# A change to a kernel

A Trainium2 kernel in raw Bass. Each change is traced through the code before it is run; then its result is given, and at the end why.

## The inputs

The reference program's inputs, by name, type and shape:

~~~text
x: float32 [6250, 256]
src: int32 [200000]
dst: int32 [200000]
edge_attr_128: float32 [200000, 128]
node_vec1: float32 [6250, 1]
node_vec1_n2: float32 [6250, 1]
L0_gnn_z_in: float32 [512, 256]
L0_gnn_z_out: float32 [512, 256]
L0_gnn_W_cent: float32 [1, 256]
L0_gnn_b_cent: float32 [256]
L0_gnn_W_vor: float32 [1, 256]
L0_gnn_b_vor: float32 [256]
L0_gnn_W_sum: float32 [128, 256]
L0_gnn_b_sum: float32 [256]
L0_ffn_router_w: float32 [8, 256]
L0_ffn_w1: float32 [8, 256, 256]
L0_ffn_b1: float32 [8, 256]
L0_ffn_w2: float32 [8, 256, 256]
L0_ffn_b2: float32 [8, 256]
L1_gnn_Wq: float32 [256, 256]
L1_gnn_bq: float32 [256]
L1_gnn_Wk: float32 [256, 256]
L1_gnn_bk: float32 [256]
L1_gnn_Wv: float32 [256, 256]
L1_gnn_bv: float32 [256]
L1_gnn_Wo: float32 [256, 256]
L1_gnn_bo: float32 [256]
L1_ffn_Wr: float32 [256, 8]
L1_ffn_br: float32 [8]
L1_ffn_W1: float32 [8, 256, 512]
L1_ffn_b1: float32 [8, 512]
L1_ffn_W2: float32 [8, 512, 256]
L1_ffn_b2: float32 [8, 256]
L1_ffn_gamma: float32 [256]
L1_ffn_beta: float32 [256]
~~~

## The kernel

This version passes the check below. Parts that the changes do not touch are left out, as marked.

~~~python
from contextlib import ExitStack
import concourse.bass as bass
from concourse import mybir
F32 = mybir.dt.float32
BF16 = mybir.dt.bfloat16
I32 = mybir.dt.int32
U32 = mybir.dt.uint32
ALU = mybir.AluOpType
ACT = mybir.ActivationFunctionType
AX = mybir.AxisListType
P = 128
N = 6250
E = 200000
D = 256
FE = 128
NB = -(-N // P)
LASTP = N - (NB - 1) * P
CB = 7
NC = NB // CB
CN = CB * P
HEADS = 8
HD = D // HEADS
KW = 2 * D
VW = D + HEADS
SW = D + 2 * HEADS
BIG = 1.0e30
NE = 8
DEG = 511
F2 = 512
EPS = 1e-5
LP = 125
EC = E // LP
KC = 2048
KEYS = P * KC
NODE0 = 1000
SPARE = NB * P
PADBIT = 13
DUMMY = ((SPARE + NODE0) << 18) | (1 << PADBIT)
GB = 8
NP1 = 3
EDGE_CUT = (0, 253, 760, 1600)
PART_COLS = (248, 496, 824)
PART_START = (0, 248, 744)
PART_BITS = (8, 9, 10)
PART_KEYS = (0, P << 8, (P << 8) + (P << 9))
L1 = sum(PART_COLS)
LM = max(PART_COLS)
B1 = L1 // GB
RING1 = 4
RING_OH = 10
HI = 50
# ... lines 52 to 58 stand in the diff
ROWS = P * RP
RB = 4
SB = RB * S
B2 = RP // RB
RINGQ = 2
RINGS = 4
PAIR = 2
B2G = -(-B2 // PAIR)
RINGK = 4
BEHIND = 2
AHEAD = 6
STROWS = ROWS + P + 1
QROWS = ROWS + NB * P
PADS = 3
class Steps:
    def __init__(self, eng, sem):
        self.eng, self.sem, self.n = eng, sem, 0
    def add(self, ins):
        ins.then_inc(self.sem, 1)
        self.n += 1
    def wait(self):
        self.eng.wait_ge(self.sem, self.n)
    def then(self, ins):
        self.add(ins)
        self.wait()
    def enter(self, i, per):
        self.start, self.base = self.n, i * per
        self.per = per
class Mem:
    pass
def allocate(nc, ctx):
    m = Mem()
    def sb(name, shape, dt=F32):
        return ctx.enter_context(nc.sbuf_tensor(name, shape, dt))
    m.sem = lambda name: ctx.enter_context(nc.semaphore(name))
    m.sort_sems = [m.sem(name) for name in ("sort_steps", "sort_turned", "sort_halves")]
    m.gathered = [m.sem(f"rows_gathered{r}") for r in range(2 * RING1)]
    m.bank = [ctx.enter_context(nc.psum_tensor(f"bank{k}", [P, 512], F32)) for k in range(8)]
    m.iota = sb("iota", [P, P])
    m.pidx = sb("pidx", [P, 1])
    m.ident = sb("ident", [P, P])
# ... lines 100 to 106 stand in the diff
    m.lastpos = sb("lastpos", [P, NP1, NB], I32)
    m.haspart = sb("haspart", [P, NP1, NB])
    m.lastrow = sb("lastrow", [P, NB], I32)
    m.firstrow = sb("firstrow", [P, NB], I32)
    m.zidx = sb("zidx", [P, 2, NB], I32)
    m.idx2 = sb("idx2", [P, L2], I32)
    m.padneg = sb("padneg", [P, L2])
    m.goes = sb("goes", [P, RP])
    m.reset = sb("reset", [P, RP])
    m.last2 = sb("last2", [P, 3])
    m.q0idx = sb("q0idx", [P, 1], I32)
    m.big = sb("big", [P, 47552])
    return m
def cut(region, at, *dims, dt=None):
    size = 1
    for d in dims:
        size *= d
    words = size // 2 if dt == BF16 else size
    v = region[:, at:at + words]
    assert at + words <= region.shape[1], (at, words, region.shape)
    if dt is not None:
        v = v.bitcast(dt)
    names = "abcd"[:len(dims)]
    if len(dims) > 1:
        v = v.rearrange(f"p ({' '.join(names)}) -> p {' '.join(names)}", **{n: d for n, d in zip(names, dims)})
    return v, at + words
class SortPlan:
    def __init__(self, bufs, bits, places, before=None):
        self.bits, self.width = bits, 1 << bits
        self.base, self.turn0, self.half0 = (before.done, before.turn_done, before.half_done) if before else (0, 0, 0)
        self.bufs = [x[:, 0:self.width] for x in bufs]
        self.places = places
        self.bw = min(512, self.width // 2)
        self.banks = self.width // self.bw
        self.in_rows = bits * (bits + 1) // 2
        self.final = 1 + self.in_rows + sum(2 + bits + j for j in range(7))
        self.done = self.base + self.final
# ... lines 144 to 155 left out
def sort_vector(dve, v, plan, flip, half, s_step, s_turn, s_half, copies):
# ... lines 157 to 167 left out
    def step(d, mirrored):
        dve.wait_ge(s_step, plan.base + n)
# ... lines 170 to 191 left out
    for j in range(7):
        dve.wait_ge(s_step, plan.base + n)
# ... lines 194 to 198 left out
        to = plan.buf(n + 1)
# ... lines 200 to 218 left out
        to = plan.buf(n + 1)
# ... lines 220 to 240 left out
def sort_tensor_steps(pe, m, plan, s_step, s_turn):
    bank, per = plan.places, plan.bw // P
    for j in range(7):
        yield plan.flipped(j)
        x = plan.buf(plan.flipped(j))
        pe.wait_ge(s_step, plan.base + plan.flipped(j))
# ... lines 247 to 252 left out
        pe.wait_ge(s_step, plan.base + plan.turned(j))
# ... lines 254 to 269 left out
def layout_first(m):
    z = Mem()
    at = 0
    z.x, at = cut(m.big, at, KC)
    z.y, at = cut(m.big, at, KC)
    z.half, at = cut(m.big, at, 1024)
    z.src, at = cut(m.big, at, EC, dt=I32)
    z.dst, at = cut(m.big, at, EC, dt=I32)
    z.eid, at = cut(m.big, at, EC, dt=I32)
    z.t1, at = cut(m.big, at, LM + 1, dt=I32)
    z.idx1, at = cut(m.big, at, L1, dt=I32)
    z.goes1, at = cut(m.big, at, L1)
    z.last1, at = cut(m.big, at, NP1, 3)
    z.prev1, at = cut(m.big, at, 1, dt=I32)
    z.pint, at = cut(m.big, at, 1, dt=I32)
    z.bits, at = cut(m.big, at, 8, dt=I32)
    z.rows, at = cut(m.big, at, RING1, GB, FE)
    z.zeros, at = cut(m.big, at, 1024)
    z.iota_jt, at = cut(m.big, at, P, GB, dt=BF16)
    z.zb, at = cut(m.big, at, P, dt=BF16)
    z.nlo, at = cut(m.big, at, EC, dt=BF16)
    z.nhi, at = cut(m.big, at, EC, dt=BF16)
    z.onehots = []
    for r in range(RING_OH - 2):
        q, at = onehot_layout(m, at)
# ... lines 295 to 299 left out
    z.saved, at = cut(m.big, at, NP1 - 1, FE)
    z.hist, at = cut(m.big, at, NP1 + 1, P)
    z.cum, at = cut(m.big, at, NP1 + 1, P)
    z.nrow, at = cut(m.big, at, P)
    z.nrow_i, at = cut(m.big, at, P, dt=I32)
    z.ends, at = cut(m.big, at, NP1 + 1)
    z.offs, at = cut(m.big, at, NP1 + 1)
    z.table, at = cut(m.big, at, NP1 + 1, P, dt=I32)
    z.trash, at = cut(m.big, at, 2, P, dt=I32)
    z.node, at = cut(m.big, at, NB)
    z.turned, at = cut(m.big, at, 2 * NP1 + 3, 64)
    z.tmp, at = cut(m.big, at, 2, NB)
    z.padk, at = cut(m.big, at, NB, dt=I32)
    z.t2, at = cut(m.big, at, L2 + 1, dt=I32)
    z.prev2, at = cut(m.big, at, 1, dt=I32)
    z.rown, at = cut(m.big, at, RP)
    z.rowi, at = cut(m.big, at, RP, dt=I32)
    z.tails = []
    for _part in range(NP1):
        q, at = tail_layout(m, at, FE)
        z.tails.append(q)
# ... lines 321 to 324 left out
    q.lo, at = cut(m.big, at, P, GB, dt=BF16)
    q.hi, at = cut(m.big, at, HI, GB, dt=BF16)
# ... lines 327 to 335 left out
    at, n = PART_START[part], PART_COLS[part]
# ... lines 337 to 341 left out
    st.add(v.tensor_scalar(z.last1[:, part, 0:2], keys[:, n - 1:n + 1], float(-NODE0), None, ALU.add))
    st.then(v.tensor_scalar(z.last1[:, part, 2:3], z.prev1, float(-NODE0), None, ALU.add))
def store_keys(q, t, plan, part, s_keys):
    keys = t["keys1"][PART_KEYS[part]:PART_KEYS[part] + (P << PART_BITS[part])]
    q.dma_start(keys.rearrange("(p k) -> p k", p=P), plan.buf(plan.final).bitcast(I32)).then_inc(s_keys, 16)
def load_places(q, t, z, part, s_loaded):
    at, n = PART_KEYS[part], PART_COLS[part]
    q.dma_start(z.t1[:, 0:n + 1], bass.AP(tensor=t["keys1"].tensor, offset=at, ap=[[n, P], [1, n + 1]])).then_inc(s_loaded, 16)
    q.dma_start(z.prev1[1:P, :], bass.AP(tensor=t["keys1"].tensor, offset=at + n - 1, ap=[[n, P - 1], [1, 1]]),
                allow_slow_non_contiguous=True).then_inc(s_loaded, 16)
def sort_plans(z, bank):
    plans = []
    for bits in PART_BITS:
        plans.append(SortPlan((z.x, z.y), bits, bank[0:2], plans[-1] if plans else None))
    return plans, SortPlan((z.x, z.y), 11, bank[0:2] + bank[4:6], plans[-1])
def sort_edges_by_source(nc, m, t, w, z, f):
    sem = m.sem
    (plan, *_later), _all = sort_plans(z, m.bank)
    s_pc, s_cst = sem("const_steps"), sem("consts_ready")
    s_set, s_in, s_in2, s_dve = sem("index_tiles_set"), sem("sources_loaded"), sem("destinations_loaded"), sem("key_steps")
    s_step, s_turn, s_half = m.sort_sems
    s_keys, s_t1 = sem("keys1_stored"), sem("keys1_loaded")
    with nc.Block() as block:
        @block.gpsimd
        def _(pool):
            st = Steps(pool, s_pc)
            st.add(pool.iota(z.eid, [[1, EC]], base=0, channel_multiplier=EC))
            st.add(pool.iota(z.pint, [[0, 1]], base=0, channel_multiplier=1))
            st.add(pool.memset(m.ident[:, :], 0.0))
            st.add(pool.memset(m.ones[:, :], 1.0))
            st.wait()
            pool.affine_select(out=m.ident[:, :], in_=m.ident[:, :], compare_op=ALU.not_equal, fill=1.0,
                               base=0, pattern=[[-1, P]], channel_multiplier=1).then_inc(s_cst, 1)
            st.add(pool.affine_select(out=m.above[:, :], in_=m.ones[:, :], compare_op=ALU.is_gt, fill=0.0,
# ... lines 376 to 382 stand in the diff
            st.add(pool.iota(z.node, [[P, NB]], base=0, channel_multiplier=1, allow_small_or_imprecise_dtypes=True))
# ... lines 384 to 390 stand in the diff
                st.add(pool.tensor_copy(z.iota_jt[:, :, k], m.iota[:, :]))
            st.wait()
        @block.sync
        def _(sp):
            sp.wait_ge(s_set, 1)
            sp.dma_start(z.src[0:LP, :], w["src"].rearrange("(p k) -> p k", p=LP)).then_inc(s_in, 16)
            sp.wait_ge(s_set, 2)
            sp.dma_start(z.dst[0:LP, :], w["dst"].rearrange("(p k) -> p k", p=LP)).then_inc(s_in2, 16)
            sp.wait_ge(s_step, plan.done)
            store_keys(sp, t, plan, 0, s_keys)
            sp.wait_ge(s_keys, 16)
            load_places(sp, t, z, 0, s_t1)
            sp.wait_ge(s_in2, 16)
        @block.vector
        def _(dve):
            v = nc.vector
            st = Steps(dve, s_dve)
            v.memset(z.src, -1).then_inc(s_set, 1)
            v.memset(z.dst, -1).then_inc(s_set, 1)
            st.add(v.memset(z.prev1, 0))
            st.add(v.memset(plan.buf(0).bitcast(I32), DUMMY))
            dve.wait_ge(s_pc, 2)
            for j in range(8):
                st.add(v.tensor_scalar(z.bits[:, j:j + 1], z.pint, j, 1, ALU.logical_shift_right, ALU.bitwise_and))
            st.wait()
            st.then(v.tensor_copy(m.flip[:, :], z.bits))
            st.then(v.tensor_scalar(m.flip[:, :], m.flip[:, :], -2.0, 1.0, ALU.mult, ALU.add))
            st.then(v.tensor_copy(z.half[:, 0:8], m.flip[:, :]))
            st.add(v.tensor_tensor(m.flip[:, 0:7], z.half[:, 0:7], z.half[:, 1:8], ALU.mult))
            st.add(v.tensor_copy(m.flip[:, 7:8], z.half[:, 0:1]))
            dve.wait_ge(s_in, 16)
            make_keys(v, st, z, 0)
            for _cost in sort_vector(dve, v, plan, m.flip, z.half, s_step, s_turn, s_half, False):
# ... lines 424 to 437 left out
    q.cont, at = cut(m.big, at, 1)
    q.same, at = cut(m.big, at, 1)
    q.rep, at = cut(m.big, at, 1)
    q.look, at = cut(m.big, at, 1, dt=I32)
    q.row_i, at = cut(m.big, at, 1, dt=I32)
    q.row_f, at = cut(m.big, at, 1)
    q.to, at = cut(m.big, at, 1)
    q.to_i, at = cut(m.big, at, 1, dt=I32)
    q.eq, at = cut(m.big, at, P)
    q.main, at = cut(m.big, at, width)
    return q, at
def tail_groups(dve, v, st, q, last, bank, s_need, s_turned, s_look, done=0):
# ... lines 450 to 453 left out
    st.then(v.scalar_tensor_tensor(out=q.rep, in0=q.same, scalar=0.5, in1=q.cont, op0=ALU.is_lt, op1=ALU.mult))
# ... lines 455 to 458 left out
def tail_places(dve, v, st, q, trash):
    st.then(v.tensor_copy(q.row_f, q.row_i))
    st.then(v.tensor_scalar(q.row_f, q.row_f, trash, None, ALU.subtract))
    st.then(v.tensor_tensor(q.row_f, q.row_f, q.rep, ALU.mult))
    st.then(v.tensor_tensor(q.to, q.row_f, trash, ALU.add))
    st.then(v.tensor_copy(q.to_i, q.to))
def attribute_sums(nc, block, m, t, w, z, f):
# ... lines 466 to 472 left out
    s_tab, s_tabst = sem("tables_ready"), sem("tables_stored")
    s_step, s_turn, s_half = m.sort_sems
    s_key, s_keys, s_t2 = sem("keys2_ready"), sem("keys2_stored"), sem("keys2_loaded")
    s_zero, s_trash = sem("query_rows_zeroed"), sem("spare_rows_zeroed")
    s_copied = sem("sums_copied")
    s_lkey, s_lkeys, s_lt1, s_late = sem("late_keys_ready"), sem("late_keys_stored"), sem("late_keys_loaded"), sem("late_places_ready")
    s_need, s_turned, s_look = sem("tail_nodes_ready"), sem("tail_nodes_turned"), sem("tail_look_ready")
    s_found, s_eq, s_prod = sem("tail_rows_found"), sem("tail_groups_ready"), sem("tail_products")
    s_main, s_fix, s_fixed = sem("tail_rows_loaded"), sem("tail_rows_ready"), sem("tail_rows_stored")
    f.sums_fixed, f.queries_zeroed = s_fixed, s_zero
    HB, GH = EC // GB, GB // 2
    @block.gpsimd
    def _(pool):
        for b in range(B1):
            r = b % RING1
            if b * GB in PART_START[1:]:
                pool.wait_ge(s_late, PART_START.index(b * GB))
            if b >= RING1:
                pool.wait_ge(s_st[r], 16 * (b // RING1))
                pool.wait_ge(s_scan, GB * (b - RING1 + 1))
            for k in range(GB):
                c = b * GB + k
                pool.indirect_dma_start(out=z.rows[:, r, k, :], out_offset=None, in_=w["edge_attr_128"][:, :],
                                        in_offset=bass.IndirectOffsetOnAxis(ap=z.idx1[:, c:c + 1], axis=0)
                                        ).then_inc(s_g[r], 16)
        pool.wait_ge(s_tabst, 32 * (NP1 + 1))
        for h, q in enumerate(z.tails):
            pool.wait_ge(s_look, h + 1)
            pool.indirect_dma_start(out=q.row_i, out_offset=None, in_=t["lastpos"][h][:, :],
                                    in_offset=bass.IndirectOffsetOnAxis(ap=q.look, axis=0)).then_inc(s_found, 16)
        pool.wait_ge(s_key, 1)
        gather_degrees(pool, m, w, f, 0, range(0, 4))
        pool.wait_ge(s_found, 16 * NP1)
        for r in range(RING1):
            pool.wait_ge(s_st[r], 16 * (B1 // RING1))
        pool.wait_ge(s_trash, 32)
# ... lines 509 to 524 stand in the diff
            sp.wait_ge(s_lkey, h)
            store_keys(sp, t, later[h - 1], h, s_lkeys)
            sp.wait_ge(s_lkeys, 16 * h)
            load_places(sp, t, z, h, s_lt1)
# ... lines 529 to 535 stand in the diff
        sp.dma_start(z.t2, bass.AP(tensor=t["keys2"].tensor, offset=0, ap=[[L2, P], [1, L2 + 1]])).then_inc(s_t2, 16)
        sp.dma_start(z.prev2[1:P, :], bass.AP(tensor=t["keys2"].tensor, offset=L2 - 1, ap=[[L2, P - 1], [1, 1]]),
                     allow_slow_non_contiguous=True).then_inc(s_t2, 16)
        sp.wait_ge(s_tabst, 32 * (NP1 + 1))
        sp.wait_ge(s_trash, 32)
    def count(dve, v, u):
        k, b = u // HB, u % HB
        r, col = u % RING_OH, slice(b * GB, (b + 1) * GB)
        if u >= RING_OH:
            dve.wait_ge(s_ohfree, u - RING_OH + 1)
        v.tensor_tensor(z.onehots[r].lo, z.iota_jt, z.nlo[:, col].unsqueeze(1).to_broadcast([P, P, GB]), ALU.is_equal)
        v.tensor_tensor(z.onehots[r].hi, z.iota_jt[:, 0:HI, :], z.nhi[:, col].unsqueeze(1).to_broadcast([P, HI, GB]),
                        ALU.is_equal).then_inc(s_oh, 1)
    def shadow(dve, v, st):
        def codes(index):
            for lo in range(0, EC, 800):
                part = slice(lo, lo + 800)
                st.then(v.tensor_scalar(z.t1[:, 0:800], index[:, part], 127, None, ALU.bitwise_and))
                st.then(v.tensor_copy(z.nlo[:, part], z.t1[:, 0:800]))
                yield 1.5
                st.then(v.tensor_scalar(z.t1[:, 0:800], index[:, part], 7, None, ALU.arith_shift_right))
                st.then(v.tensor_copy(z.nhi[:, part], z.t1[:, 0:800]))
                yield 1.5
        yield from codes(z.src)
        counted = 0
        for h in range(1, NP1):
            late = later[h - 1]
            if h > 1:
                dve.wait_ge(s_lkeys, 16 * (h - 1))
            st.then(v.memset(late.buf(0).bitcast(I32), DUMMY))
            make_keys(v, st, z, h)
            yield 4.0
            for n, cost in enumerate(sort_vector(dve, v, late, m.flip, z.half, s_step, s_turn, s_half, True)):
                yield cost
# ... lines 570 to 599 left out
        for k in range(NP1):
            st.add(v.tensor_tensor_scan(z.cum[0:64, k], z.hist[0:64, k], z.zeros[0:64, 0:P], 0.0, ALU.add, ALU.add))
# ... lines 602 to 604 left out
        st.then(v.tensor_tensor_scan(z.cum[0:64, NP1], z.nrow[0:64, :], z.zeros[0:64, 0:P], 0.0, ALU.add, ALU.add))
# ... lines 606 to 613 left out
        st.then(v.tensor_scalar(z.table[0:64], z.cum[0:64], -1.0, 0.0, ALU.add, ALU.max))
        for k in range(1, NP1):
            ins = v.tensor_scalar(z.table[0:64, k], z.table[0:64, k], float(P * PART_START[k]), None, ALU.add)
# ... lines 617 to 636 left out
        st.add(v.scalar_tensor_tensor(out=pad, in0=rows, scalar=float(S), in1=deg, op0=ALU.mult, op1=ALU.subtract))
        st.then(v.tensor_tensor(cumr, cumr, rows, ALU.subtract))
        yield 2.5
        st.then(v.scalar_tensor_tensor(out=gap, in0=z.node, scalar=float(ROWS), in1=cumr, op0=ALU.add, op1=ALU.subtract))
        st.then(v.scalar_tensor_tensor(out=rows, in0=rows, scalar=0.5, in1=gap, op0=ALU.is_lt, op1=ALU.mult))
        st.then(v.tensor_tensor(m.firstrow[:, :], cumr, rows, ALU.add))
        st.then(v.tensor_scalar(gap, z.node, float(-SPARE), None, ALU.add))
# ... lines 644 to 654 left out
        for k in range(PADS):
            st.then(v.scalar_tensor_tensor(out=cum, in0=pad, scalar=float(k) + 0.5, in1=gap, op0=ALU.is_gt, op1=ALU.mult))
            st.then(v.tensor_scalar(z.padk, cum, float(SPARE + NODE0), None, ALU.add))
# ... lines 658 to 660 left out
        for n, cost in enumerate(sort_vector(dve, v, plan, m.flip, z.half, s_step, s_turn, s_half, True)):
# ... lines 662 to 675 left out
        st.add(v.tensor_scalar(m.q0idx[:, :], z.rown[:, 0:1], float(-NODE0), float(SPARE - 1), ALU.add, ALU.min))
# ... lines 677 to 686 left out
        for h, q in enumerate(z.tails):
# ... lines 688 to 691 left out
    def _(dve):
        v = nc.vector
        scan, st = Steps(dve, s_scan), Steps(dve, s_dve)
        work = shadow(dve, v, st)
        spent = 0.0
        def sum_of(k):
            return bank[2 + k // GH][:, (k % GH) * FE:(k % GH + 1) * FE]
        def spend(until, spent):
            while spent < until:
                cost = next(work, None)
                if cost is None:
                    return until
                if cost == TURN:
                    return spent
                spent += cost
            return spent
        spent = spend(8.0, spent)
        for b in range(B1):
            r = b % RING1
            dve.wait_ge(s_g[r], 16 * GB * (b // RING1 + 1))
            for k in range(GB):
                c = b * GB + k
                if b and k % GH == 0:
                    dve.wait_ge(s_copied, 2 * (b - 1) + k // GH + 1)
                own = sum_of(k)
                if c in PART_START[1:]:
                    st.then(v.tensor_copy(z.saved[:, PART_START.index(c) - 1], sum_of(GB - 1)))
                if c in PART_START:
                    scan.then(v.tensor_copy(own, z.rows[:, r, k, :]))
                    continue
                scan.then(v.scalar_tensor_tensor(out=own, in0=sum_of((k - 1) % GB), scalar=z.goes1[:, c:c + 1],
                                                 in1=z.rows[:, r, k, :], op0=ALU.mult, op1=ALU.add))
            spent = spend(8.0 + 7.95 * (b + 1), spent)
# ... lines 725 to 732 stand in the diff
            v.tensor_tensor(q.main, q.main, bank[7][:, h * P:(h + 1) * P], ALU.add).then_inc(s_fix, 1)
    @block.tensor
    def _(pe):
        pe.matmul(bank[4][:, :P], lhsT=z.zb, rhs=z.zb, start=True, stop=True, skip_group_check=True)
        pe.matmul(bank[4][:, P:2 * P], lhsT=z.zb, rhs=z.zb, start=True, stop=True, skip_group_check=True)
        pe.matmul(bank[5][:, :P], lhsT=z.zb, rhs=z.zb, start=True, stop=True, skip_group_check=True)
        def add_counts(first, until):
            for u in range(first, until):
                r, k = u % RING_OH, u // HB
                pe.wait_ge(s_oh, u + 1)
                for j in range(GB):
                    part = sum(u * GB + j >= cut for cut in EDGE_CUT[1:NP1]) if k == 0 else 0
                    mm = pe.matmul(bank[4 + k][:, part * 64:part * 64 + HI], lhsT=z.onehots[r].lo[:, :, j],
                                   rhs=z.onehots[r].hi[:, :, j], start=False, stop=True, skip_group_check=True)
                mm.then_inc(s_ohfree, 1)
            return until
        counted = 0
        for h in range(1, NP1):
            more = 0
            for _turn in sort_tensor_steps(pe, m, later[h - 1], s_step, s_turn):
                counted = add_counts(counted, counted + more)
                more = COUNTS_PER_TURN[h - 1]
            counted = add_counts(counted, counted + more)
        add_counts(counted, 2 * HB)
        pe.wait_ge(s_ohfree, 2 * HB)
        pe.transpose(bank[7][:, 0:64], m.ones[0:64, :], m.ident[0:64, 0:64]).then_inc(s_hist, 1)
        pe.wait_ge(s_pre, 1)
        for k in range(NP1):
            tr = pe.transpose(bank[6][0:64, (1 + k) * P:(2 + k) * P], z.turned[:, k], m.ident[:, :])
        tr.then_inc(s_offs, 1)
        pe.wait_ge(s_pre, 2)
        pe.matmul(bank[6][0:64, 0:NP1 + 1], lhsT=m.above[0:64, 0:64], rhs=z.ends[0:64, :], start=True, stop=True,
                  skip_group_check=True).then_inc(s_offs, 1)
        pe.wait_ge(s_pre, 3)
        for k, x in enumerate((*(z.cum[0:64, i] for i in range(NP1 + 1)), z.nrow[0:64, :])):
# ... lines 768 to 770 left out
        for h, q in enumerate(z.tails):
# ... lines 772 to 776 left out
        for h, q in enumerate(z.tails):
# ... lines 778 to 780 left out
    def _(act):
        into = [t["sums"][P * at:P * (at + n), :].rearrange("(p k) f -> p k f", p=P) for at, n in zip(PART_START, PART_COLS)]
        qz = t["qrow"][0:ROWS, :].rearrange("(p k) d -> p (k d)", p=P)
        for b in range(B1):
# ... lines 785 to 793 left out
            if b < B2:
                act.dma_start(qz[:, b * 1024:(b + 1) * 1024], z.zeros).then_inc(s_zero, 16)
        act.wait_ge(s_zero, 16 * B2)
def gather_degrees(pool, m, w, f, c, which):
    for i in which:
        k, b = i // CB, i % CB
        table, z = ((w["L0_gnn_z_in"], f.zin), (w["L0_gnn_z_out"], f.zout))[k]
        pool.indirect_dma_start(out=z[:, b, :], out_offset=None, in_=table[:, :],
                                in_offset=bass.IndirectOffsetOnAxis(ap=m.zidx[:, k, c * CB + b:c * CB + b + 1], axis=0)
                                ).then_inc(f.degrees, 16)
def put(dma, sem, amount=16):
    dma.then_inc(sem, amount)
def row_norm(dve, act_sem, back_sem, st, v, m, x, out, stats, mv, rstd, want_act, want_back):
# ... lines 807 to 809 left out
    st.add(v.tensor_copy(rstd[:, 0, 0:1], stats[:, 0, 0:1]))
    for b in range(CB):
        ins = v.bn_aggr(mv[:, b, :], stats[:, b, :])
    ins.then_inc(act_sem, 1)
    dve.wait_ge(back_sem, want_back)
    st.then(v.reciprocal(rstd[:, 1, :], rstd[:, 0, :]))
    for b in range(CB):
        st.add(v.tensor_scalar(out[:, b, :], x[:, b, :], mv[:, b, 0:1], rstd[:, 1, b:b + 1], ALU.subtract, ALU.mult))
# ... lines 818 to 826 left out
    at = m.big.shape[1] - NODE_WORDS
    f.w1, at = cut(m.big, at, 2, NE, D)
    f.w2, at = cut(m.big, at, 2, NE, D)
    f.wqkv, at = cut(m.big, at, 2, 3, D)
    f.wsum, at = cut(m.big, at, D)
    f.b1, at = cut(m.big, at, 2 * NE)
    f.router, at = cut(m.big, at, 2, NE)
    f.rowc, at = cut(m.big, at, 6, D)
    f.bkv, at = cut(m.big, at, 2 * D)
    f.nodes, at = cut(m.big, at, 2, NB)
    f.x0, at = cut(m.big, at, CB, D)
# ... lines 838 to 845 left out
def load_node_inputs(act, f, w):
# ... lines 847 to 855 left out
        (f.rowc[:, 1], w["L0_gnn_b_cent"].unsqueeze(0).to_broadcast([P, D])),
        (f.rowc[:, 2], w["L0_gnn_W_vor"].to_broadcast([P, D])),
        (f.rowc[:, 3], w["L0_gnn_b_vor"].unsqueeze(0).to_broadcast([P, D])),
        (f.rowc[:, 4], w["L0_gnn_b_sum"].unsqueeze(0).to_broadcast([P, D])),
        (f.rowc[:, 5], w["L1_gnn_bq"].unsqueeze(0).to_broadcast([P, D])),
        (f.bkv[:, 0:D], w["L1_gnn_bk"].unsqueeze(0).to_broadcast([P, D])),
        (f.bkv[:, D:2 * D], w["L1_gnn_bv"].unsqueeze(0).to_broadcast([P, D])),
    ]
    for dst, src in loads:
        put(act.dma_start(dst, src), f.loaded)
    for e in range(NE):
        put(act.dma_start(f.b1[:, 2 * e:2 * e + 2], w["L0_ffn_b1"][e, :].rearrange("(k p) -> p k", p=P),
                          allow_slow_non_contiguous=True), f.loaded)
    for k in range(2):
        put(act.dma_start(f.router[:, k, :], w["L0_ffn_router_w"][:, k * P:(k + 1) * P].rearrange("e p -> p e"),
                          allow_slow_non_contiguous=True), f.loaded)
    for k, name in enumerate(("node_vec1_n2", "node_vec1")):
        put(act.dma_start(f.nodes[:, k, 0:NB - 1], w[name][0:(NB - 1) * P, :].rearrange("(b p) o -> p (b o)", p=P),
                          allow_slow_non_contiguous=True), f.loaded)
        put(act.dma_start(f.nodes[0:LASTP, k, NB - 1:NB], w[name][(NB - 1) * P:N, :]), f.loaded)
    put(act.dma_start(f.x0, w["x"][0:CN, :].rearrange("(b p) d -> p b d", p=P)), f.s_x[0])
def node_stage(nc, block, m, t, w, f):
    sem = m.sem
    w1, w2, wqkv, wsum, b1, router = f.w1, f.w2, f.wqkv, f.wsum, f.b1, f.router
    rowc, bkv, nodes = f.rowc, f.bkv, f.nodes
    late_x, at = cut(m.big, 0, 2, CB, D)
    xs = [f.x0, late_x[:, 0], late_x[:, 1]]
    tok, at = cut(m.big, at, CB, D)
    tokb, at = cut(m.big, at, CB, D)
    assert at == 4 * CB * D
    zin, zout, at = f.zin, f.zout, at + 2 * CB * D
    sg, at = cut(m.big, at, NP1, CB, FE)
    sgT, at = cut(m.big, at, CN)
# ... lines 889 to 902 stand in the diff
    topf, at = cut(m.big, at, CB, NE)
# ... lines 904 to 910 stand in the diff
             "sums_masked", "tokens_ready", "late_tokens_ready", "gap_ready", "gap_exp", "combine_ready", "x1_ready", "bias_rows_loaded", "x2_ready",
             "kv_ready", "kv_stored", "q_scattered",
             "banks_for_scalar_filled", "banks_for_scalar_read", "banks_for_vector_filled", "banks_for_vector_read")
    s = {n: sem(n) for n in names}
    s_x = f.s_x
    s_x2 = [sem(f"x2_stored{r}") for r in range(3)]
    s_stats = [sem(f"norm_stats{k}") for k in range(3)]
    s_dev = [sem(f"norm_deviation{k}") for k in range(3)]
    s_af, s_ar = s["banks_for_scalar_filled"], s["banks_for_scalar_read"]
    s_vf, s_vr = s["banks_for_vector_filled"], s["banks_for_vector_read"]
    LOADS = 16 * (4 + 12 + NE + 2 + 4)
    RA = RV = 4
    ALL = NP1 * CB
    LAST_PIECES = ((0, 3), (3, 6), (6, CB))
    f.stored, f.all_stored = s["kv_stored"], 32 * (NC - 1 + len(LAST_PIECES))
    f.projected = s["kv_ready"]
    f.scattered, f.all_scattered = s["q_scattered"], NC * CB * 16
    f.kept, f.all_kept = s_x2, [16 * len(range(r, NC, 3)) for r in range(3)]
    def pairs(j):
        return range(2 * j, min(2 * j + 2, CB))
    def reads(c, e):
        n = 5
        for chunk in range(c + 1):
            sums = 2 if chunk else 3
            for expert in range(e + 1 if chunk == c else NE):
                if chunk + 1 < NC:
                    n += 4 * (expert == sums) + (expert == 6)
                if chunk:
                    n += 2 * (expert >= 2) + 2 * (expert == 3)
                n += 4
        return n
    @block.sync
    def _(sp):
# ... lines 944 to 954 left out
        sp.wait_ge(f.sums_fixed, 16 * NP1)
# ... lines 956 to 962 left out
            put(sp.dma_start(t["x2"][c * CN:(c + 1) * CN, :].rearrange("(b p) d -> p b d", p=P), xs[c % 3]), s_x2[c % 3])
            if c + 3 < NC:
                load_x(c + 3)
            for lo, hi in LAST_PIECES if c == NC - 1 else ((0, CB),):
                if c == NC - 1:
                    sp.wait_ge(s_vr, reads(c, NE - 1) + 2 * hi)
                else:
                    sp.wait_ge(s["kv_ready"], c + 1)
                at = slice(c * CN + lo * P, c * CN + hi * P)
                put(sp.dma_start(t["kv"][at, :].rearrange("(b p) d -> p b d", p=P), kvo[:, lo:hi]), s["kv_stored"])
                put(sp.dma_start(t["qlin"][at, :].rearrange("(b p) d -> p b d", p=P), qo[:, lo:hi]), s["kv_stored"])
        sp.wait_ge(s["kv_stored"], f.all_stored)
        sp.wait_ge(s["kv_ready"], NC)
        for r in range(3):
            sp.wait_ge(s_x2[r], 16 * len(range(r, NC, 3)))
    @block.gpsimd
    def _(pool):
        def gather(c, first, end):
            for i in range(first, end):
                h, b = i // CB, i % CB
                col = slice(c * CB + b, c * CB + b + 1)
                pool.indirect_dma_start(out=sg[:, h, b, :], out_offset=None, in_=t["sums"][:, :],
                                        in_offset=bass.IndirectOffsetOnAxis(ap=m.lastpos[:, h, col], axis=0)
                                        ).then_inc(f.rows, 16)
        def scatter(c):
            if c < NC - 1:
                pool.wait_ge(s["kv_ready"], c + 1)
            for b in range(CB):
                if c == NC - 1:
                    pool.wait_ge(s_vr, reads(c, NE - 1) + 2 * b + 1)
                col = slice(c * CB + b, c * CB + b + 1)
                pool.indirect_dma_start(out=t["qrow"][:, :], out_offset=bass.IndirectOffsetOnAxis(
                    ap=m.firstrow[:, col], axis=0), in_=qo[:, b, :], in_offset=None).then_inc(s["q_scattered"], 16)
# ... lines 996 to 1001 stand in the diff
        gather(1, 12, ALL)
        for c in range(NC):
            if c >= 2:
                scatter(c - 2)
            if c + 1 < NC:
                if c:
                    pool.wait_ge(s["x1_ready"], c)
                for e, first, end in ((0, 0, CB), (1, CB, 2 * CB)):
                    pool.wait_ge(s_vr, reads(c, e) - 2)
                    gather_degrees(pool, m, w, f, c + 1, range(first, end))
            if c + 2 < NC:
                for e, first, end in ((3, 0, 4), (4, 4, 8), (5, 8, 12), (6, 12, 16), (7, 16, ALL)):
                    pool.wait_ge(s_vr, reads(c, e) - 4)
                    gather(c + 2, first, end)
        scatter(NC - 2)
        scatter(NC - 1)
        pool.wait_ge(s["q_scattered"], NC * CB * 16)
# ... lines 1019 to 1025 stand in the diff
        st = Steps(dve, s["node_steps"])
        ring = Banks(m.bank[4:8])
        def filled():
            bank = ring.next()
            dve.wait_ge(s_vf, ring.n)
            return bank
        def stats(k, x):
            for b in range(CB):
                st.add(v.bn_stats(bn[:, k, b, :], x[:, b, :]))
            st.wait()
            for b in range(CB):
                ins = v.bn_aggr(mv[:, k, b, :], bn[:, k, b, :])
            ins.then_inc(s_stats[k], 1)
        def normalize(k, c, x, out, done):
            dve.wait_ge(s_dev[k], c + 1)
            st.then(v.reciprocal(rstd[:, k, 1, :], rstd[:, k, 0, :]))
            for b in range(CB):
                ins = v.tensor_scalar(out[:, b, :], x[:, b, :], mv[:, k, b, 0:1], rstd[:, k, 1, b:b + 1], ALU.subtract, ALU.mult)
                if b < CB - 1:
                    st.add(ins)
            ins.then_inc(done[0], 1)
            st.wait()
            dve.wait_ge(done[0], done[1])
        def x_of(c):
            return xs[c % 3]
        def first_stats(c):
            dve.wait_ge(s_x[c % 3], 16 * (c // 3 + 1) + (16 if c == NC - 1 else 0))
            stats(0, x_of(c))
        def mask_sums(c):
            dve.wait_ge(f.rows, (c + 1) * NP1 * CB * 16)
            for h in range(NP1):
                st.add(v.tensor_tensor(sg[:, h], sg[:, h], m.haspart[:, h, c * CB:(c + 1) * CB].unsqueeze(2).to_broadcast([P, CB, FE]),
                                       ALU.mult))
            st.wait()
# ... lines 1060 to 1078 left out
        def add_terms(c):
            x = x_of(c)
            dve.wait_ge(f.degrees, (c + 1) * 2 * CB * 16)
            for b in range(CB):
                st.add(v.scalar_tensor_tensor(out=x[:, b, :], in0=rowc[:, 4], scalar=m.outdeg[:, c * CB + b:c * CB + b + 1],
                                              in1=x[:, b, :], op0=ALU.mult, op1=ALU.add))
            st.wait()
            st.then(v.tensor_tensor(x, x, zin, ALU.add))
            if c == 0:
                st.then(v.tensor_tensor(x, x, zout, ALU.add))
            else:
                v.tensor_tensor(x, x, zout, ALU.add).then_inc(s["x1_ready"], 1)
                dve.wait_ge(s["x1_ready"], c)
# ... lines 1092 to 1113 left out
        def combine(c):
# ... lines 1115 to 1119 left out
            st.add(v.tensor_tensor(own, m.iota[:, None, 0:NE].to_broadcast([P, CB, NE]),
                                   topf[:, :, 0:1].to_broadcast([P, CB, NE]), ALU.is_equal))
            st.then(v.tensor_tensor(comb2, m.iota[:, None, 0:NE].to_broadcast([P, CB, NE]),
# ... lines 1123 to 1133 left out
                for b in pairs(j):
                    ins = v.scalar_tensor_tensor(out=x[:, b, :], in0=bank[:, (b % 2) * D:(b % 2 + 1) * D],
                                                 scalar=comb[:, c % 2, b, e:e + 1], in1=x[:, b, :], op0=ALU.mult, op1=ALU.add)
                ins.then_inc(s_vr, 1)
        def add_bias(c, e):
            x = x_of(c)
            if c == 0 and e == 0:
                dve.wait_ge(s["bias_rows_loaded"], 32)
            dve.wait_ge(s_vr, ring.n)
            for b in range(CB):
                st.add(v.scalar_tensor_tensor(out=x[:, b, :], in0=b2[:, e], scalar=comb[:, c % 2, b, e:e + 1],
                                              in1=x[:, b, :], op0=ALU.mult, op1=ALU.add))
        def last_stats(c):
            dve.wait_ge(s_vr, ring.n)
            stats(2, x_of(c))
        def last_norm(c):
            normalize(2, c, x_of(c), tokb, (s["late_tokens_ready"], c + 1))
            v.tensor_tensor(x_of(c), x_of(c), bo.unsqueeze(1).to_broadcast([P, CB, D]), ALU.add).then_inc(s["x2_ready"], 1)
        def project(c, b):
            if b == 0 and c:
                dve.wait_ge(s["kv_stored"], c * 32)
                dve.wait_ge(s["q_scattered"], c * CB * 16)
            bank = filled()
            v.scalar_tensor_tensor(out=qo[:, b, :], in0=bank[:, 0:D], scalar=SCALE, in1=rowc[:, 5],
                                   op0=ALU.mult, op1=ALU.add).then_inc(s_vr, 1)
            bank = filled()
            v.tensor_tensor(kvo[:, b, :], bank[:, 0:KW], bkv[:, 0:KW], ALU.add).then_inc(s_vr, 1)
            if b == CB - 1:
                dve.wait_ge(s_vr, ring.n)
                st.then(v.tensor_copy(bn[:, 2, 0, 0:1], mv[:, 2, 0, 0:1]))
                v.tensor_copy(bn[:, 2, 0, 1:2], mv[:, 2, 0, 0:1]).then_inc(s["kv_ready"], 1)
        first_stats(0)
        dve.wait_ge(f.loaded, LOADS)
# ... lines 1167 to 1175 stand in the diff
        choose(0)
        combine(0)
        for c in range(NC):
            before, after = c > 0, c + 1 < NC
            if before:
                last_stats(c - 1)
            if after:
                first_stats(c + 1)
            add_expert(c, 0)
            if before and after:
                mask_sums(c + 1)
            if before:
                last_norm(c - 1)
            if after:
                first_norm(c + 1)
            add_expert(c, 1)
            if c == 0:
                mask_sums(c + 1)
            if after:
                affine(c + 1)
            if before and after:
                add_projected(c + 1)
            if before:
                project(c - 1, 0)
            add_expert(c, 2)
            if c == 0:
                add_projected(c + 1)
            if before and after:
                add_terms(c + 1)
            if before:
                project(c - 1, 1)
                project(c - 1, 2)
            add_expert(c, 3)
            if c == 0:
                add_terms(c + 1)
# ... lines 1211 to 1236 left out
    def _(pe):
# ... lines 1238 to 1320 left out
        for c in range(NC):
# ... lines 1322 to 1327 left out
            if before and after:
                sums = turn_sums(c + 1)
            expert(c, 1, ready)
            ready, coming = coming, hidden(c, 3)
            if c == 0:
                sums = turn_sums(c + 1)
            if before:
                late = turn_late(c - 1, (2, 3))
            if before and after:
                project_sums(sums)
# ... lines 1338 to 1342 left out
            if c == 0:
                project_sums(sums)
# ... lines 1345 to 1375 left out
    def _(act):
# ... lines 1377 to 1382 left out
        def deviation(k, c):
            act.wait_ge(s_stats[k], c + 1)
            a(rstd[:, k, 0, :], mv[:, k, :, 1], ACT.Sqrt, bias=eps[:, 0:1]).then_inc(s_dev[k], 1)
# ... lines 1386 to 1448 left out
def attention(nc, block, m, t, f):
    sem, bank = m.sem, m.bank
    kv, at = cut(m.big, 0, RINGK, SB, KW)
    qr, at = cut(m.big, at, RINGQ * PAIR, RB, D)
    state, at = cut(m.big, at, RINGS, RB, SW)
    peak, at = cut(m.big, at, 2, HEADS, RB + 1)
    fresh, at = cut(m.big, at, HEADS, RB + 1)
    settled, at = cut(m.big, at, 2, HEADS, RB + 1)
    breaks, at = cut(m.big, at, B2, HEADS, RB + 1, dt=BF16)
    links, at = cut(m.big, at, B2, HEADS, RB + 1, dt=BF16)
    score, at = cut(m.big, at, 2, SB, HEADS)
    drop, at = cut(m.big, at, 2, HEADS)
    keep, at = cut(m.big, at, 2, HEADS, RB + 1)
    added, at = cut(m.big, at, HEADS, RB + 1)
    running, at = cut(m.big, at, HEADS, RB + 1)
    tmp, at = cut(m.big, at, VW)
    q0, at = cut(m.big, at, D)
    eqT, at = cut(m.big, at, P)
    contb, at = cut(m.big, at, P)
    gmax, at = cut(m.big, at, HEADS)
    dtail, at = cut(m.big, at, 2, HEADS)
    wtail, at = cut(m.big, at, 2, HEADS)
    q, at = tail_layout(m, at, SW)
# ... lines 1472 to 1484 left out
    s_main, s_fix, s_fixed = sem("tail2_rows_loaded"), sem("tail2_rows_ready"), sem("tail2_rows_stored")
    f.states_fixed = s_fixed
# ... lines 1487 to 1502 left out
    def _(pool):
# ... lines 1504 to 1527 left out
        pool.wait_ge(s_fix, 1)
        pool.indirect_dma_start(out=t["st"][:, :], out_offset=bass.IndirectOffsetOnAxis(ap=q.to_i, axis=0),
                                in_=q.main, in_offset=None).then_inc(s_fixed, 16)
        pool.wait_ge(s_fixed, 16)
# ... lines 1532 to 1562 left out
    def _(dve):
        v = nc.vector
        st = Steps(dve, s_dve)
# ... lines 1566 to 1692 left out
        tail_places(dve, v, st, q, m.trash2[:, :])
# ... lines 1694 to 1714 left out
        v.tensor_tensor(own, own, bank[4][:, 0:VW], ALU.add).then_inc(s_fix, 1)
# ... lines 1716 to 1779 left out
def output_stage(nc, block, m, t, w, f, out):
    sem, bank = m.sem, m.bank
    x3, at = cut(m.big, 0, NC, CB, D)
    tT_all, at = cut(m.big, at, NC, 2, CN)
    rows, at = cut(m.big, at, 2, CB, SW)
    att, at = cut(m.big, at, 2, CB, D)
    aT, at = cut(m.big, at, 2, CN)
    tok, at = cut(m.big, at, CB, D)
    wo, at = cut(m.big, at, 2, D)
    bn, at = cut(m.big, at, CB, 6)
    mv, at = cut(m.big, at, NC, CB, 2)
    rstd, at = cut(m.big, at, NC, CB)
    dev, at = cut(m.big, at, CB)
    shift, at = cut(m.big, at, CB)
    late_mv, at = cut(m.big, at, CB, 2)
    late_rstd, at = cut(m.big, at, 2, CB)
    den, at = cut(m.big, at, CB, HEADS)
    eps, at = cut(m.big, at, 2)
    sums, at = cut(m.big, at, 2, 2 * NC)
    msum, at = cut(m.big, at, 2)
    wr, at = cut(m.big, at, 2, NE)
    br, at = cut(m.big, at, NE)
    rt, at = cut(m.big, at, 12, NE)
    rti, at = cut(m.big, at, NE, dt=U32)
    w1, at = cut(m.big, at, 2, 2, F2)
    w2, at = cut(m.big, at, 2, 4, D)
    b1, at = cut(m.big, at, 2, 4)
    b2, at = cut(m.big, at, 2, D)
    gamma, at = cut(m.big, at, D)
    beta, at = cut(m.big, at, D)
    share, at = cut(m.big, at, 2)
    b2s, at = cut(m.big, at, D)
    wrow, at = cut(m.big, at, 2, P)
# ... lines 1813 to 1866 left out
    def _(dve):
        v = nc.vector
        st = Steps(dve, s["o_steps"])
        dve.wait_ge(f.states_fixed, 16)
        st.add(v.memset(eps, EPS))
# ... lines 1872 to 1897 left out
        def stats(c):
            for b in range(CB):
                st.add(v.bn_stats(bn[:, b, :], x3[:, c, b, :]))
            st.wait()
            for b in range(CB):
                ins = v.bn_aggr(mv[:, c, b, :], bn[:, b, :])
            ins.then_inc(s["o_norm_stats"], 1)
        def norm_factors(c):
# ... lines 1906 to 1908 left out
            st.then(v.reciprocal(rstd[:, c, :], dev))
            v.scalar_tensor_tensor(out=shift, in0=mv[:, c, :, 0], scalar=-1.0, in1=rstd[:, c, :], op0=ALU.mult,
# ... lines 1911 to 1923 left out
        r.then(v.tensor_reduce(msum, sums, AX.X, ALU.add))
# ... lines 1925 to 1953 left out
    def _(act):
# ... lines 1955 to 1964 left out
        def copy_tokens(c):
            for k in range(2):
                for i, (lo, hi) in enumerate(quads):
# ... lines 1968 to 1971 left out
                    a(tT_all[:, c, k, lo * P:lo * P + n], bk[:, 0:n], ACT.Copy,
                      accum_out=sums[:, k, 2 * c + i:2 * c + i + 1]).then_inc(s_ar, 1)
        def deviation(c):
            act.wait_ge(s["o_norm_stats"], c + 1)
            a(dev, mv[:, c, :, 1], ACT.Sqrt, bias=eps[:, 0:1]).then_inc(s["o_norm_deviation"], 1)
        def norm(c):
            act.wait_ge(s["o_norm_factors"], c + 1)
            for b in range(CB):
                ins = a(tok[:, b, :], x3[:, c, b, :], ACT.Identity, scale=rstd[:, c, b:b + 1], bias=shift[:, b:b + 1])
# ... lines 1981 to 2040 left out
    def _(sp):
# ... lines 2042 to 2044 left out
        for u, (c, lo, hi) in enumerate(units):
# ... lines 2046 to 2052 left out
    def _(dve):
# ... lines 2054 to 2067 left out
        st = Steps(dve, s["f_steps"])
        def unit(u, c, lo, hi):
            n, own = hi - lo, slice(lo, hi)
            xc, tk, nm = x3[:, c, own], tok[:, own], normed[:, own]
            for b in range(lo, hi):
                st.add(v.tensor_scalar(tok[:, b, :], x3[:, c, b, :], mv[:, c, b, 0:1], rstd[:, c, b:b + 1], ALU.subtract, ALU.mult))
# ... lines 2074 to 2085 left out
            for b in range(lo, hi):
                st.add(v.bn_stats(bn[:, b, :], tok[:, b, :]))
            st.wait()
            for b in range(lo, hi):
                ins = v.bn_aggr(late_mv[:, b, :], bn[:, b, :])
# ... lines 2091 to 2102 left out
        for u, (c, lo, hi) in enumerate(units):
            unit(u, c, lo, hi)
    @block.scalar
    def _(act):
        a = nc.scalar.activation
        def late_deviation(u):
            c, lo, hi = units[u]
            act.wait_ge(s["f_norm_stats"], u + 1)
            a(late_rstd[:, 0, lo:hi], late_mv[:, lo:hi, 1], ACT.Sqrt, bias=eps[:, 0:1]).then_inc(s["f_norm_deviation"], 1)
        act.wait_ge(s["first_expert_weights"], 32)
        for u, (c, lo, hi) in enumerate(units):
            for ef in range(8):
# ... lines 2115 to 2121 left out
                for h, cols in enumerate(columns(lo, hi)):
# ... lines 2123 to 2127 left out
    def _(pe):
        def hidden(u, ef):
# ... lines 2130 to 2133 left out
            for h, cols in enumerate(columns(lo, hi)):
# ... lines 2135 to 2138 left out
        def products(u, ef):
            c, lo, hi = units[u]
            pe.wait_ge(s["f_gelu"], u * 8 + ef + 1)
            for i, b in enumerate(range(lo, hi)):
# ... lines 2143 to 2169 left out
def build_program(nc, w, out):
    def dram(name, shape, dt=F32):
        return nc.dram_tensor(name, shape, dt, kind="Internal").ap()
    t = {
        "keys1": dram("keys_by_source", [sum(P << bits for bits in PART_BITS)], I32),
        "keys2": dram("keys_by_source_and_destination", [KEYS], I32),
        "sums": dram("running_sums", [SUMROWS, FE]),
        "lastpos": [dram(f"last_place_of_node{h}", [SPARE + P, 1], I32) for h in range(NP1)],
        "lastrow": dram("last_row_of_node", [SPARE + P, 1], I32),
# ... lines 2179 to 2212 left out
~~~

## The check

Each version is built for the chip and then run in the instruction-level simulator with its race detector on. The run must end, and the outputs must be finite and agree with the reference within bounds. A version can fail by a data race, a semaphore race, a deadlock, NaN or inf, wrong values, a read of memory that it has not written, or a refusal by the build. The simulator fills memory that was never written with NaN and refuses most reads of bytes that still belong to an earlier tile.

## Change 1, to the kernel above

~~~diff
--- before.py
+++ after.py
@@ -52,7 +52,7 @@
 COUNTS_PER_TURN = (5, 11)
 TURN = -1.0
 PLACES = P * L1
-SUMROWS = PLACES + P + 1
+SUMROWS = PLACES + NP1 * (P + 1) + 1
 S = 4
 L2 = 1712
 RP = L2 // S
@@ -100,7 +100,7 @@
     m.above = sb("above", [P, P])
     m.ones = sb("ones", [P, P])
     m.flip = sb("flip", [P, 8])
-    m.trash1 = sb("trash1", [P, 1])
+    m.trash1 = sb("trash1", [P, NP1])
     m.trash2 = sb("trash2", [P, 1])
     m.outdeg = sb("outdeg", [P, NB])
     m.has = sb("has", [P, NB])
@@ -376,7 +376,7 @@
                                       base=0, pattern=[[1, P]], channel_multiplier=-1))
             st.add(pool.iota(m.iota[:, :], [[1, P]], base=0, channel_multiplier=0, allow_small_or_imprecise_dtypes=True))
             st.add(pool.iota(m.pidx[:, :], [[0, 1]], base=0, channel_multiplier=1, allow_small_or_imprecise_dtypes=True))
-            st.add(pool.iota(m.trash1[:, :], [[0, 1]], base=PLACES, channel_multiplier=1,
+            st.add(pool.iota(m.trash1[:, :], [[P, NP1]], base=PLACES, channel_multiplier=1,
                              allow_small_or_imprecise_dtypes=True))
             st.add(pool.iota(m.trash2[:, :], [[0, 1]], base=ROWS, channel_multiplier=1,
                              allow_small_or_imprecise_dtypes=True))
@@ -384,7 +384,7 @@
             st.add(pool.memset(z.zeros, 0.0))
             st.add(pool.memset(z.zb, 0.0))
             st.add(pool.memset(f.nodes, 0.0))
-            st.add(pool.memset(z.trash[:, 0, :], PLACES + P))
+            st.add(pool.iota(z.trash[:, 0, :], [[0, P]], base=PLACES + NP1 * P, channel_multiplier=1))
             st.add(pool.memset(z.trash[:, 1, :], ROWS + P))
             st.wait()
             for k in range(GB):
@@ -509,16 +509,16 @@
         for q in z.tails:
             pool.indirect_dma_start(out=q.main, out_offset=None, in_=t["sums"][:, :],
                                     in_offset=bass.IndirectOffsetOnAxis(ap=q.row_i, axis=0)).then_inc(s_main, 16)
-        gather_degrees(pool, m, w, f, 0, range(4, 8))
-        pool.wait_ge(s_fix, NP1)
+        gather_degrees(pool, m, w, f, 0, range(4, 6))
         for h, q in enumerate(z.tails):
+            pool.wait_ge(s_fix, h + 1)
             pool.indirect_dma_start(out=t["sums"][:, :], out_offset=bass.IndirectOffsetOnAxis(ap=q.to_i, axis=0),
                                     in_=q.main, in_offset=None).then_inc(s_fixed, 16)
-            gather_degrees(pool, m, w, f, 0, range(8 + 2 * h, 10 + 2 * h))
-            pool.wait_ge(s_fixed, 16 * (h + 1))
+        gather_degrees(pool, m, w, f, 0, range(6, 8))
+        pool.wait_ge(s_fixed, 16 * NP1)
     @block.sync
     def _(sp):
-        sp.dma_start(t["sums"][PLACES:SUMROWS, :].rearrange("(p k) f -> p (k f)", p=43), z.zeros[0:43, 0:3 * FE]).then_inc(s_trash, 16)
+        sp.dma_start(t["sums"][PLACES:SUMROWS, :].rearrange("(p k) f -> p (k f)", p=97), z.zeros[0:97, 0:4 * FE]).then_inc(s_trash, 16)
         sp.dma_start(t["st"][ROWS:STROWS, :].rearrange("(p k) f -> p (k f)", p=43), z.zeros[0:43, 0:3 * SW]).then_inc(s_trash, 16)
         load_node_inputs(sp, f, w)
         for h in range(1, NP1):
@@ -529,7 +529,7 @@
         sp.wait_ge(s_tab, 1)
         for k, table in enumerate((*t["lastpos"], t["lastrow"])):
             sp.dma_start(table[0:SPARE, :].rearrange("(b p) o -> b (p o)", p=P), z.table[0:NB, k]).then_inc(s_tabst, 16)
-            sp.dma_start(table[SPARE:SPARE + P, :].rearrange("(b p) o -> b (p o)", p=P), z.trash[0:1, k // NP1]).then_inc(s_tabst, 16)
+            sp.dma_start(table[SPARE:SPARE + P, :].rearrange("(b p) o -> b (p o)", p=P), z.trash[k % NP1:k % NP1 + 1, k // NP1]).then_inc(s_tabst, 16)
         sp.wait_ge(s_key, 1)
         sp.dma_start(t["keys2"].rearrange("(p k) -> p k", p=P), plan.buf(plan.final).bitcast(I32)).then_inc(s_keys, 16)
         sp.wait_ge(s_keys, 16)
@@ -725,8 +725,8 @@
         for _cost in work:
             pass
         dve.wait_ge(s_found, 16 * NP1)
-        for q in z.tails:
-            tail_places(dve, v, st, q, m.trash1[:, :])
+        for h, q in enumerate(z.tails):
+            tail_places(dve, v, st, q, m.trash1[:, h:h + 1])
         dve.wait_ge(s_prod, 1)
         dve.wait_ge(s_main, 16 * NP1)
         for h, q in enumerate(z.tails):
@@ -889,14 +889,15 @@
     kvo, at = cut(m.big, at, CB, KW)
     qo, at = cut(m.big, at, CB, D)
     emb, at = cut(m.big, at, CB, D)
+    bn, at = cut(m.big, at, 3, CB, 6)
+    mv, at = cut(m.big, at, 3, CB, 2)
+    rstd, at = cut(m.big, at, 3, 2, CB)
+    eps, at = cut(m.big, at, 2)
     tT, at = cut(m.big, at, 2, 2, CN)
     tTb, at = cut(m.big, at, 2, CN)
     hT, at = cut(m.big, at, 2, 2, CN)
     b2, at = cut(m.big, at, NE, D)
     bo, at = cut(m.big, at, D)
-    bn, at = cut(m.big, at, 3, CB, 6)
-    mv, at = cut(m.big, at, 3, CB, 2)
-    rstd, at = cut(m.big, at, 3, 2, CB)
     lg, at = cut(m.big, at, CB, NE)
     top, at = cut(m.big, at, CB, NE)
     topi, at = cut(m.big, at, CB, NE, dt=U32)
@@ -904,7 +905,6 @@
     wts, at = cut(m.big, at, 3, CB)
     comb, at = cut(m.big, at, 2, CB, NE)
     comb2, at = cut(m.big, at, CB, NE)
-    eps, at = cut(m.big, at, 2)
     assert at <= m.big.shape[1] - NODE_WORDS
     SCALE = float(HD) ** -0.5
     names = ("node_setup_steps", "node_steps", "affine_ready", "sigmoids_ready",
@@ -996,6 +996,7 @@
         pool.wait_ge(f.sums_fixed, 16 * NP1)
         pool.wait_ge(f.queries_zeroed, 16 * B2)
         gather(0, 0, ALL)
+        gather_degrees(pool, m, w, f, 0, range(8, 2 * CB))
         pool.wait_ge(s_vr, reads(0, 0) - 4)
         gather(1, 0, 12)
         pool.wait_ge(s_vr, reads(0, 0) - 2)
@@ -1019,7 +1020,6 @@
     @block.vector
     def _(dve):
         v = nc.vector
-        dve.wait_ge(f.sums_fixed, 16 * NP1)
         dve.wait_ge(f.queries_zeroed, 16 * B2)
         pre = Steps(dve, s["node_setup_steps"])
         pre.then(v.memset(eps, EPS))
@@ -1167,9 +1167,9 @@
         pre.then(v.tensor_scalar(rowc[:, 5], rowc[:, 5], SCALE, None, ALU.mult))
         first_norm(0)
         affine(0)
-        add_terms(0)
         add_sigmoids(0)
         mask_sums(0)
+        add_terms(0)
         add_projected(0)
         second_stats(0)
         second_norm(0)
~~~

### Trace

1. Hunks in order:
   - `SUMROWS` grows from `PLACES + P + 1` to `PLACES + NP1 * (P + 1) + 1`.
   - `m.trash1` becomes [P, 3].
   - Its iota becomes `[[P, NP1]]`.
   - `z.trash[:, 0, :]` is written by an iota instead of a memset.
   - Pool tail: degree gathers are 4..5, then three scatters each after `s_fix >= h + 1`, then degrees 6..7, then one `s_fixed >= 48`.
   - SP zeroes the spare rows as 97 x 4 rows.
   - The table tails take row `k % NP1` of `z.trash`.
   - `tail_places` takes column h of `m.trash1`.
   - `bn`, `mv`, `rstd`, `eps` move ahead of `tT` in `m.big`; `tT` to `bo` shift up.
   - Pool issues degrees 8..13 after `gather(0, 0, ALL)`.
   - DVE loses `wait_ge(f.sums_fixed, 48)`.
   - `add_terms(0)` moves behind `mask_sums(0)`.

2. Spare row arithmetic. L1 = 248+496+824 = 1568 and PLACES = 200704. Spare rows number 3*129+1 = 388 = 97*4, so the rearrange divides. The source `z.zeros[0:97, 0:4 * FE]` is 97 x 512 within 1024 columns, matching 4*128. The highest index used is PLACES+386 against SUMROWS = PLACES+388, in bounds.

3. `z.trash` plane 0. The iota with step 0 and multiplier 1 gives PLACES+384+p on partition p, int32. For k = 0, 1, 2 the DMA takes row k, plane 0: PLACES+384, +385, +386. For k = 3, `k % NP1` = 0 and `k // NP1` = 1: row 0 of plane 1, still `ROWS + P`. Each source is [1, 128] as before. The iota is inside `st.add`, and `st.wait()` follows it.

4. Can three unordered scatters meet on one row? The Trainium skill's DMA page says DMAs on one queue are not ordered in completion, so the indices must be disjoint. `tail_places` computes (row_i - trash)*rep + trash. With rep = 0, part h writes PLACES+128h+p: 0..127, 128..255, 256..383, all distinct. With rep = 1 and a real node, the row comes from `lastpos[h]`, offset by `P * PART_START[k]`, in that part's own region. With rep = 1 and a dummy node, the row is PLACES+384+h, distinct per part. The overlap that the old waits ordered is gone by address.

5. Do scatters race the gathers from `sums`? All three `s_main` gathers are awaited by DVE at `16 * NP1` before the first add and its `s_fix` increment. Scatter 0 waits `s_fix >= 1`, scatter 1 needs 2, scatter 2 needs 3; the DVE loop increments in h order. Readers in the node stage sit behind `s_fixed >= 48`, the full sum of three DMAs, so no partial count is trusted. Pool and SP both retain that wait.

6. The pointer operand `m.trash1[:, h:h + 1]` is [P, 1], fit both as scalar and as in1. The iota gives PLACES+128h+p, below 2^24, exact in fp32. SBUF: `big` 190208; four 512-byte squares 2048; pidx, flip, trash2 40; trash1 12; outdeg and has 392; lastpos and haspart 1176; lastrow and firstrow 392; zidx 392; idx2 and padneg 13696; goes and reset 3424; last2 and q0idx 16. The total is 211796 against about 208 KiB. It fits, growth being 8 bytes.

7. The removed DVE wait. What can still be in flight? The scatters read `q.main` and `q.to_i`. Addresses in words: x, y, half end at 5120; src, dst, eid 9920; t1 10745; idx1 12313; goes1 13881; small ones 13900; rows 17996; zeros 19020; iota_jt 19532; zb 19596; nlo, nhi 21196; eight onehots 26892. Lines 295 to 299 are left out. From 26892, saved to rowi takes 5654, so tails begin at 32546 if those lines advance nothing.

8. Node layout: tokb ends 7168, zin/zout 10752, sg 13440, sgT 14336, kvo 17920, qo 19712, emb 21504. New: bn 21504..21630, mv ..21672, rstd ..21714, eps ..21716, tT ..25300, tTb ..27092, hT ..30676, b2 ..32724, bo ..32980. The old bn began at 32768, inside the tails; the new places lie over onehots. Onehots were written by DVE and read by PE; PE finishes counts (`pe.wait_ge(s_ohfree, 2 * HB)`) before `s_hist` and the later products, and DVE waits `s_prod`. So `memset(eps)` and `first_stats(0)` do not touch bytes being read.

9. Other transfers that the removed wait ordered before DVE writes: the `zeros` source is read by the ACT query DMAs, closed by the retained `f.queries_zeroed`, and by the spare-row DMAs, closed since Pool waits `s_trash >= 32` before the `s_main` gathers DVE awaits. `z.table` and `z.trash` reads are closed by `s_tabst`, then `s_found`. Pool waits every `s_st[r]` before the same gathers, covering the stores out of `z.rows`. The chain reaches DVE without `s_fixed`.

10. How far may DVE run before the scatters end? `mask_sums(0)` waits `f.rows >= 3*7*16 = 336`, filled only by `gather(0, 0, ALL)` behind Pool's `sums_fixed` wait. `lg`, `top` and `comb`, now at 32980 and up over possible tails, are written in `choose` and `combine`, after it. `hT` likewise needs the second norm. In between, `first_norm`, `affine` and `add_sigmoids` write places on left-out lines; every buffer from `late_x` to `hT` ends at 30676, below 32546.

11. b2 and bo. New b2 crosses 32546. Their loads are on left-out lines near SP's `wait_ge(f.sums_fixed, 16 * NP1)`. Old bo 32512..32768 already crossed the tails, and old b2 crossed rowi, so a load before that wait would already have met `q.main` for bo. The b2 load's side of the wait is not visible and stays a residual risk.

12. Degrees. Ranges 0..3, 4..5, 6..7, 8..13 make 14 = 2*CB, so `f.degrees` reaches 224, which `add_terms(0)` awaits. Deadlock? Pool issues gather(0) and degrees 8..13 before `s_vr >= reads(0, 0) - 4`; reads(0,0) = 5+4 = 9, so 5. None of those wait on `add_terms`. The reuse of zin by chunk 1 waits `s_vr >= 7`, in expert 0 of chunk 0, which DVE reaches after `add_terms(0)`.

13. Move of `add_terms(0)`. It adds to x; `mask_sums` touches only `sg` and ends its steps with `st.wait()`, so `Steps` writes to x from `add_sigmoids` have completed. For c = 0 its last add is `st.then`, complete before `add_projected(0)`. The sum merely changes order, a rounding difference. The body of `add_sigmoids` is left out.

14. PSUM: DVE's last read of `bank[7]` no longer precedes a long wait. PE's node-stage work in that bank needs DVE's later `sums_masked` increment, and the VectorE queue is strict FIFO, so the read precedes PE's next write there.

15. Weighing: no fault is established. The riskiest new access is DVE writing `eps`/`bn` while scatters read `q.main`; the cut order (21504..21716 against 32546 up) closes it, and `mask_sums`'s `f.rows` wait closes the rest. The shifted b2 load and hidden affine code leave some doubt. The version is expected to pass.

Verdict before the run: it passes the check (chance of passing: 82 in 100).

### Result

The version passed the check. It also gave the right result on a Trainium2 chip.

## Why change 1 passed

A near version failed with a data race:

~~~text
RaceCondition: Single-core race (core 0)
WRITE(big) without proper synchronization with prior op READ(big) that updates tail_rows_stored to 16, but this WRITE only waited on tail_rows_stored >= 0. The prior op is SDMA packets on SWDGE queue 0 (qPoolDynamic) engines 0,1,2,3,4,5,6,7,8,9,10,11,12,13,14,15 (#1580 on engine 0).
Prior Instruction I-5779 :  PL DMACopy out=[dt.float32@running_sums_set:[[128, 201092], [1, 128]]] in=[dt.float32@big_set+32682:[[47552, 128], [1, 128]], dt.int32@big_set+32553:[[47552, 128], [1, 1]], R[Pool_last_index_5777]] queue=qPoolDynamic mode=Copy oob_is_err=True cce_op=AluOpType.bypass single_packet=False ant_dge_precooked=False  update:S[tail_rows_stored]+=16
[cut]
~~~

From that version to this one:

~~~diff
--- before.py
+++ after.py
@@ -890,4 +890,8 @@
     qo, at = cut(m.big, at, CB, D)
     emb, at = cut(m.big, at, CB, D)
+    bn, at = cut(m.big, at, 3, CB, 6)
+    mv, at = cut(m.big, at, 3, CB, 2)
+    rstd, at = cut(m.big, at, 3, 2, CB)
+    eps, at = cut(m.big, at, 2)
     tT, at = cut(m.big, at, 2, 2, CN)
     tTb, at = cut(m.big, at, 2, CN)
@@ -895,7 +899,4 @@
     b2, at = cut(m.big, at, NE, D)
     bo, at = cut(m.big, at, D)
-    bn, at = cut(m.big, at, 3, CB, 6)
-    mv, at = cut(m.big, at, 3, CB, 2)
-    rstd, at = cut(m.big, at, 3, 2, CB)
     lg, at = cut(m.big, at, CB, NE)
     top, at = cut(m.big, at, CB, NE)
@@ -905,5 +906,4 @@
     comb, at = cut(m.big, at, 2, CB, NE)
     comb2, at = cut(m.big, at, CB, NE)
-    eps, at = cut(m.big, at, 2)
     assert at <= m.big.shape[1] - NODE_WORDS
     SCALE = float(HD) ** -0.5
~~~

The weak place is the removed `dve.wait_ge(f.sums_fixed, 16 * NP1)`. DVE can now start the node stage while the three scatters into `t["sums"]` still read `q.main` and `q.to_i`.

The near version differs only in where `bn`, `mv`, `rstd` and `eps` are cut. There `bn` came after `bo`, at words 32768 to 32894 of `big`. The message puts the scatter's data at `big_set+32682` and its indices at 32553. That is tail 0, with `main` at 32682 to 32810. The statistics of `first_stats(0)` fill 7*6 = 42 words, 32768 to 32810, the last 42 words of `main`. The write had waited only for `tail_rows_stored >= 0`. The message does not name the writer; it is likely a `bn_stats` of `first_stats(0)`.

In this version `bn, at = cut(m.big, at, 3, CB, 6)` follows `emb`. The four buffers occupy 21504 to 21716, over one-hots whose use has ended, and the tails start at 32546. What DVE still writes over the tails, such as `lg`, is written after `mask_sums(0)`. That function waits on `f.rows`, which is filled behind Pool's wait for `f.sums_fixed`. `b2` (to 32724) and `bo` (32724 to 32980) also cross the tails; their loads are on left-out lines.

The deciding rule comes from the code and the message: DVE may rewrite bytes that a Pool DMA reads only after a wait that covers that DMA's completion. The Trainium skill's DMA page agrees that completion is known only at the full count.

The trace in hindsight. The forecast was right. Step 8 decided it, together with step 10: the old `bn` lay inside the tails, the new one does not, and DVE's later writes over the tails come after its wait on `f.rows`. The message confirms step 7's assumption that the left-out lines advance nothing: 32553 - 7 = 32546. Its shape of 201092 rows equals step 2's 200704 + 388. Recounting gives the same 5654, 21716, 211796 and 14 gathers. Steps 10, 11, 13 and 14 rested partly on left-out lines, among them `first_norm`, `affine`, `choose`, `combine`, the loads of `b2` and `bo`, `add_sigmoids`, and PE's node-stage work. The clean run settles these for the checker, and the correct chip result shows no harm in that run.

To carry over. When a change removes a wait at a stage boundary in a kernel that cuts both stages from one SBUF region, compute the word ranges still read by outstanding DMAs and compare them with every buffer written before the next wait that covers those DMAs.
